# A change to a kernel

A Trainium2 kernel in Tile for eight cores. Each change is traced through the code before it is run; then its result is given, and at the end why.

## The inputs

From the reference program:

~~~python
kernel_name = 'mk_sandwich_d1_jaxref_r8_123417'
~~~

The reference program's inputs, by name, type and shape, before any split over the cores:

~~~text
L0_attn_X: bfloat16 [2, 1024, 128]
L0_attn_Wq: bfloat16 [128, 128]
L0_attn_Wv: bfloat16 [128, 128]
L0_attn_q_norm_w: bfloat16 [16, 8]
L0_attn_v_norm_w: bfloat16 [16, 8]
L0_ffn_Wqkv: bfloat16 [6, 128, 3072]
L0_ffn_q_scale: bfloat16 [6, 64]
L0_ffn_k_scale: bfloat16 [6, 64]
L0_ffn_Wo: bfloat16 [6, 1024, 128]
L0_ffn_ln_g: bfloat16 [6, 128]
L0_ffn_ln_b: bfloat16 [6, 128]
L0_ffn_W1: bfloat16 [6, 128, 682]
L0_ffn_b1: bfloat16 [6, 682]
L0_ffn_W2: bfloat16 [6, 341, 128]
L0_ffn_b2: bfloat16 [6, 128]
~~~

## The kernel

This version passes the check below. Parts that the changes do not touch are left out, as marked.

~~~python
import math
import ml_dtypes
import numpy as np
import concourse.bass as bass
from concourse import mybir
BF = mybir.dt.bfloat16
F32 = mybir.dt.float32
ALU = mybir.AluOpType
ACTF = mybir.ActivationFunctionType
AX = mybir.AxisListType
NCORES = 8
DEPTH = 6
T = 256
HALO = 32
NP = 8
INNER = 341
SET_EXP = "natural_log_exp_and_others"
SET_GELU = "gelu_and_others"
C24 = float(2.0**24)
def input_shard_spec():
    return {"L0_attn_X": ("core_a", ("core_b", "hbm"), None)}
def _consts():
# ... lines 23 to 27 left out
    base = (half + 0.4 * 64) / (1.4 * 64)
    sgn = np.where(d < 32, 1.0, -1.0)
    c = {}
    c["ident"] = np.eye(128)
    c["cmat"] = np.eye(128) - 1.0 / 128
    c["odiv"] = np.full((128, 128), 1.0 / 128)
    c["perm"] = np.eye(128)[p ^ 32]
    c["oblk"] = (p[:, None] // 64 == np.arange(2)[None]).astype(float)
    c["ow"] = np.stack([(p[:, None] // 32 == 2 * (p[None] // 64) + wl) for wl in range(2)], 1).astype(float).reshape(128, 256)
    c["ndelta"] = -(p[:, None] % 32 == np.arange(32)[None]).astype(float)
    s16 = np.zeros((128, 8, 16))
    sbt = np.zeros((128, 8, 128))
    for j in range(8):
        for par in range(2):
            s16[64 * par : 64 * par + 64, j, 2 * j + par] = 1.0
            sbt[2 * j + par, j, 64 * par : 64 * par + 64] = 1.0
    c["s16"] = s16.reshape(128, 128)
    c["sbt"] = sbt.reshape(128, 1024)
    c["sel"] = np.repeat((p[:, None] == np.arange(DEPTH)[None]).astype(float)[:, :, None], 130, 2).reshape(128, -1)
    c["tri"] = (p[:, None] <= p[None]).astype(float)
    c["bm"] = (p[:, None] // 8 == np.arange(16)[None]).astype(float)
    def tab(t, sign_pow, mul):
        tr = (t - 112.0)[None]
        sc = base[:, None] ** (sign_pow * tr / 16.0)
        ang = theta[:, None] * tr
        return np.stack([np.cos(ang) * sc * mul, np.sin(ang) * sc * sgn[:, None] * mul], 1).reshape(128, -1)
    c["bq"] = tab(np.arange(0.0, T), 1.0, 8.0 * 4096)
    c["bk"] = tab(np.arange(-HALO * 1.0, T), -1.0, 4096.0)
    NEG = -1.0e30
    i = (p % 32)[:, None]
    kk = np.arange(64)[None]
    c["msA"] = np.where((kk >= i) & (kk <= i + 32), 0.0, NEG)
    kt = (p % 64)[:, None]
    it = np.arange(32)[None]
    mt = np.where((kt >= it) & (kt <= it + 32), 0.0, NEG)
    c["mtA"] = np.repeat(mt[:, None], 2, 1).reshape(128, 64)
    off, cols, arrs = {}, 0, []
    first = ("ident", "tri", "bm")
    for k, v in [(k, c[k]) for k in first] + [(k, v) for k, v in c.items() if k not in first]:
        off[k] = (cols, v.shape[1])
        cols += v.shape[1]
        arrs.append(v)
    main = np.concatenate(arrs, 1).astype(ml_dtypes.bfloat16)
    ms_first = np.where((p[:, None] < 32) & (kk < 32), NEG, c["msA"])
    mt_first = np.repeat(mt[:, None], 2, 1)
    mt_first[:, 0] = np.where(p[:, None] < 32, NEG, mt_first[:, 0])
    rank = []
    for r in range(NCORES):
        first = r % 4 == 0
        ms = ms_first if first else c["msA"]
        mtb = mt_first.reshape(128, 64) if first else c["mtA"]
        flag = np.full((128, 1), 0.0 if first else 1.0)
        pm = np.zeros((128, 8))
        for q in range(NCORES):
            if q // 4 == r // 4 and q < r:
                pm[:, q] = 1.0
        rank.append(np.concatenate([ms, mtb, flag, pm, np.zeros((128, 1))], 1))
    rank = np.stack(rank).astype(ml_dtypes.bfloat16)
    return main, off, rank, np.eye(128, dtype=np.float32)
HOP = {"PE": 200, "ACT": 150, "DVE": 150, "POOL": 140, "NET": 50}
class _Val:
    def __init__(self, tag=None):
        self.tag, self.ap, self.writers, self.refs = tag, None, [], 0
class _Op:
    __slots__ = ("eng", "cost", "fn", "alts", "deps", "succ", "vals", "prio", "left", "ready", "fin", "mode", "idx", "bonus", "pen", "tab")
class _Sched:
    def __init__(self, slots, idle_pe):
        self.ops, self.slots, self.bonus, self.idle_pe, self.pen = [], slots, 0, idle_pe, {}
    def op(self, eng, cost, fn, r=(), w=(), after=(), mode=0, alts=(), tab=0):
        o = _Op()
        o.eng, o.cost, o.fn, o.mode, o.idx, o.bonus = eng, cost, fn, mode, len(self.ops), self.bonus
        o.pen, o.tab = self.pen, tab
        o.alts = [(eng, cost, fn), *alts] if alts else ()
        o.deps, o.succ, o.vals = set(), [], list(dict.fromkeys([*r, *w]))
        for v in r:
            o.deps.update(v.writers)
        for v in w:
            if v.tag is not None:
                o.deps.update(v.writers)
            v.writers.append(o)
        o.deps.update(after)
        for v in o.vals:
            v.refs += 1
        self.ops.append(o)
        return o
# ... lines 113 to 176 left out
def _act(n):
    return 93 + 0.77 * n
def _dve(n, fast=False):
    return 68 + (0.52 if fast else 1.04) * n
def _pe(k, n):
    return k * max(30, 0.517 * n)
def kernel(tc, ins, outs):
    from contextlib import ExitStack
    nc = tc.nc
    V, S, G, PE = nc.vector, nc.scalar, nc.gpsimd, nc.tensor
# ... lines 187 to 190 left out
    NM = main_np.shape[1]
    NEARLY = 272
    NR = rank_np.shape[2]
    groups = [list(range(NCORES))]
    with ExitStack() as es:
        cp = es.enter_context(tc.sbuf_pool(name="cp", bufs=1))
        wp = es.enter_context(tc.sbuf_pool(name="wp", bufs=1))
        sp = es.enter_context(tc.sbuf_pool(name="sp", bufs=1))
        es1 = es.enter_context(ExitStack())
        pp = es1.enter_context(tc.psum_pool(name="pp", bufs=8))
        def ps(name="ps", dt=F32, n=512):
            return pp.tile([128, n], dt, name=name, tag="ps")
        gath = cp.tile([128, 8, 8], F32, name="gath")
        evx = [cp.tile([128, 8, 33], BF, name=f"evx{i}") for i in range(DEPTH)]
        evy = [cp.tile([128, 8, 2], BF, name=f"evy{i}") for i in range(DEPTH)]
        eo = cp.tile([128, 8, 256], BF, name="eo")
        cc = es.enter_context(
            tc.collective(
                replica_groups=groups,
                shared_outs=[gath[:], eo[:]] + [e[:] for e in evx] + [e[:] for e in evy],
                sems=2 + 2 * DEPTH,
            )
        )
        def gather(dst, src, k):
            inc = cc.remote_dma_broadcast_einops(dst, src, remote_sem=cc.sems[k], repeat="R p f -> S p R f")
            cc.wait_inc(cc.sems[k], inc, acquire=[dst])
        pid_s = nc.sync.partition_id()
        pid_v = nc.vector.partition_id()
        prev_v = nc.vector.snap((pid_v + 7) % 8)
        ET = mybir.EngineType
        ctrl = es.enter_context(ExitStack())
        ctrl.enter_context(tc.manual_schedule(engines={ET.PE, ET.Activation, ET.DVE, ET.Pool, ET.SP}))
        pre = [S.preload_act_table_set(SET_EXP)]
        x0 = cp.tile([128, 2, 128], BF, name="x0")
        nc.sync.dma_start(out=x0[:], in_=ins["L0_attn_X"].rearrange("o (t p) d -> p (o t) d", p=128))
        wqv = cp.tile([128, 2, 128], BF, name="wqv")
        nc.scalar.dma_start(out=wqv[:, 0, :], in_=ins["L0_attn_Wq"][:, :])
        nc.scalar.dma_start(out=wqv[:, 1, :], in_=ins["L0_attn_Wv"][:, :])
        cm = cp.tile([128, NM], BF, name="cm")
        nc.sync.dma_start(out=cm[:, 0:NEARLY], in_=main_d[:, 0:NEARLY])
        qvw = cp.tile([128, 2, 128], BF, name="qvw")
        nc.sync.dma_start(out=qvw[:, 0, :], in_=ins["L0_attn_q_norm_w"].rearrange("h d -> (h d)").partition_broadcast(128))
        nc.sync.dma_start(out=qvw[:, 1, :], in_=ins["L0_attn_v_norm_w"].rearrange("h d -> (h d)").partition_broadcast(128))
        rk = cp.tile([128, NR], BF, name="rk")
        nc.sync.dma_start(out=rk[:], in_=rank_d[bass.ds(pid_s, 1), :, :].rearrange("o p f -> p (o f)"))
        identf = cp.tile([128, 128], F32, name="identf")
        nc.sync.dma_start(out=identf[:], in_=identf_d[:, :])
        NV = 11 * 128
        rows = cp.tile([128, NV], BF, name="rows")
        G.memset(rows[:], 0.0)
        wqkv = [wp.tile([128, 3072], BF, name=f"wqkv{i}") for i in range(DEPTH)]
        wo = [wp.tile([128, 8, 128], BF, name=f"wo{i}") for i in range(DEPTH)]
        w1 = [wp.tile([128, 2, 384], BF, name=f"w1{i}") for i in range(DEPTH)]
        w2 = [wp.tile([128, 3, 128], BF, name=f"w2{i}") for i in range(DEPTH)]
# ... lines 245 to 256 left out
        for i in range(DEPTH):
            if i:
                nc.sync.dma_start(out=wqkv[i][:], in_=ins["L0_ffn_Wqkv"][i])
            nc.sync.dma_start(out=wo[i][:], in_=ins["L0_ffn_Wo"][i].rearrange("(j p) n -> p j n", p=128))
            nc.sync.dma_start(out=w1[i][:, 0, 0:341], in_=ins["L0_ffn_W1"][i, :, 0:341])
            nc.sync.dma_start(out=w1[i][:, 1, 0:341], in_=ins["L0_ffn_W1"][i, :, 341:682])
            nc.sync.dma_start(out=w2[i][:, 0:2, :], in_=ins["L0_ffn_W2"][i, 0:256].rearrange("(j p) n -> p j n", p=128))
            nc.sync.dma_start(out=w2[i][0:85, 2, :], in_=ins["L0_ffn_W2"][i, 256:341])
        def C(k, lo=0, hi=None):
            o, n = off[k]
            return cm[:, o + lo : o + (n if hi is None else hi)]
        ident = C("ident")
        bmA = C("bm")
        msB = rk[:, 0:64]
        mtB = rk[:, 64:128]
        eps = cp.tile([128, 2], F32, name="eps")
        V.memset(eps[:, 0:1], 1e-5)
        V.memset(eps[:, 1:2], 1e-8)
        rkf = cp.tile([128, 16], F32, name="rkf")
        flag = rkf[:, 0:1]
        pm = rkf[:, 1:9]
        def expact(*a, **k):
            return S.activation(*a, **k)
        def rsqrt(out, in_, scale=1.0, bias=None, tmp_shape=None, tag="rs"):
            t = sp.tile(tmp_shape, F32, name="rst" + tag)
            expact(t[:], in_, ACTF.Ln, scale=scale, **({} if bias is None else {"bias": bias}))
            expact(out, t[:], ACTF.Exp, scale=-0.5)
        def layernorm_nat(src, dst, mv_name):
            mv = sp.tile([128, 2, 2], F32, name="mv" + mv_name)
            for t in range(2):
                st = sp.tile([128, 6], F32, name=f"st{t}" + mv_name)
                V.bn_stats(st[:], src[t])
                V.bn_aggr(mv[:, t, :], st[:])
            rs = sp.tile([128, 2, 1], F32, name="rs" + mv_name)
            rsqrt(rs[:], mv[:, :, 1:2], bias=eps[:, 0:1], tmp_shape=[128, 2, 1], tag="ln" + mv_name)
            for t in range(2):
                V.tensor_scalar(dst[t], src[t], mv[:, t, 0:1], rs[:, t, :], op0=ALU.subtract, op1=ALU.mult)
        kn = cp.tile([128, 2, 128], BF, name="kn")
        tps = pp.tile([128, 4, 128], BF, name="tps", tag="ps")
        for t in range(2):
            PE.transpose(tps[:, 2 + t, :], wqv[:, t, :], ident)
        layernorm_nat([x0[:, t, :] for t in range(2)], [kn[:, t, :] for t in range(2)], "a")
        for t in range(2):
            PE.transpose(tps[:, t, :], kn[:, t, :], ident)
        tsb = cp.tile([128, 4, 128], BF, name="tsb")
        S.copy(tsb[:], tps[:])
        kq = cp.tile([128, 2, 128], BF, name="kq")
        G.tensor_tensor(kq[:], kn[:], qvw[:, 0, :].unsqueeze(1).to_broadcast([128, 2, 128]), op=ALU.mult)
        qv = ps("qv")
        for t in range(2):
            PE.matmul(qv[:, 256 * t : 256 * t + 256], tsb[:, t, :], tsb[:, 2:4, :], start=True, stop=True)
        sq = sp.tile([128, 512], F32, name="sq0")
        S.square(sq[:], qv[:])
        bmv = sp.tile([128, 16, 8], F32, name="bmv")
        G.tensor_tensor(bmv[:], bmA.unsqueeze(2).to_broadcast([128, 16, 8]), qvw[:, 1, :].rearrange("p (h e) -> p h e", e=8), op=ALU.mult)
        ss0 = sp.tile([128, 64], F32, name="ss0")
        V.tensor_reduce(ss0[:], sq[:].rearrange("p (g e) -> p g e", e=8), axis=AX.X, op=ALU.add)
        rr0 = sp.tile([128, 64], F32, name="rr0")
        rsqrt(rr0[:], ss0[:], scale=0.125, bias=eps[:, 1:2], tmp_shape=[128, 64], tag="rms")
        kw = cp.tile([128, 2, 16, 8, 8], BF, name="kw")
        for t in range(2):
            E = V if t == 0 else G
            E.tensor_tensor(
                kw[:, t],
                kq[:, t, :].rearrange("p (h d) -> p h d", d=8).unsqueeze(3).to_broadcast([128, 16, 8, 8]),
                qvw[:, 1, :].rearrange("p (h e) -> p h e", e=8).unsqueeze(2).to_broadcast([128, 16, 8, 8]),
                op=ALU.mult,
            )
        qvn = cp.tile([128, 2, 256], BF, name="qvn")
        V.tensor_tensor(qvn[:].rearrange("p t (g e) -> p (t g) e", e=8), qv[:].rearrange("p (g e) -> p g e", e=8), rr0[:].unsqueeze(2).to_broadcast([128, 64, 8]), op=ALU.mult)
        sps = ps("sps")
        for t in range(2):
            PE.matmul(sps[:, 128 * t : 128 * t + 128], kq[:, t, :], qvn[:, t, 128:256], start=True, stop=True)
        kv = cp.tile([128, 2, 16, 8, 8], BF, name="kv")
        def mkv(t):
            V.tensor_tensor(kv[:, t], kw[:, t], qvn[:, t, 128:256].rearrange("p (h e) -> p h e", e=8).unsqueeze(2).to_broadcast([128, 16, 8, 8]), op=ALU.mult)
        mkv(0)
        sm = sp.tile([128, 2, 16, 8], F32, name="sm")
        V.tensor_tensor(sm[:], sps[:, 0:256].rearrange("p (t h e) -> p t h e", t=2, e=8), bmv[:].unsqueeze(1).to_broadcast([128, 2, 16, 8]), op=ALU.mult)
        sc = cp.tile([128, 2, 8], F32, name="sc")
        V.tensor_reduce(sc[:], sm[:].rearrange("p t h e -> p t e h"), axis=AX.X, op=ALU.add)
        send0 = cp.tile([128, 8], F32, name="send0")
        V.tensor_tensor(send0[:], sc[:, 0, :], sc[:, 1, :], op=ALU.add)
        gather(gath[:], send0[:], 0)
        qtp = pp.tile([128, 2, 128], BF, name="qtp", tag="ps")
        for t in range(2):
            PE.transpose(qtp[:, t, :], qvn[:, t, 0:128], ident)
        qT = cp.tile([128, 2, 128], BF, name="qT")
        S.copy(qT[:], qtp[:])
        oloc = cp.tile([128, 2, 128], F32, name="oloc")
        for t in range(2):
# ... lines 348 to 352 left out
            for hh in range(2):
                pr = sp.tile([128, 64, 8], F32, name=f"pr{hh}")
                V.tensor_tensor(pr[:], css[hh][:].rearrange("p (g e) -> p g e", e=8), qvn[:, t, 64 * hh : 64 * hh + 64].unsqueeze(2).to_broadcast([128, 64, 8]), op=ALU.mult)
                V.tensor_reduce(
                    oloc[:, t, 64 * hh : 64 * hh + 64].rearrange("p (h e) -> p h e", e=8),
                    pr[:].rearrange("p (h d) e -> p h e d", d=8),
                    axis=AX.X,
                    op=ALU.add,
                )
                if t == 0 and hh == 0:
                    mkv(1)
        wu = ps("wu")
        def warm_up(k):
            for _ in range(k):
                PE.matmul(wu[:, 0:256], ident, cm[:, 0:256], start=True, stop=True, skip_group_check=True)
        warm_up(24)
        V.tensor_copy(rkf[:, 0:9], rk[:, 128:137])
        gm = sp.tile([128, 8, 8], F32, name="gm")
        V.tensor_tensor(gm[:], gath[:], pm.unsqueeze(2).to_broadcast([128, 8, 8]), op=ALU.mult)
        car = sp.tile([128, 2, 8], F32, name="car")
        V.tensor_reduce(car[:, 0, :], gm[:].rearrange("p r e -> p e r"), axis=AX.X, op=ALU.add)
        V.tensor_tensor(car[:, 1, :], car[:, 0, :], sc[:, 0, :], op=ALU.add)
        cb = sp.tile([128, 2, 16, 8], BF, name="cb")
        V.tensor_tensor(cb[:], bmA.unsqueeze(1).unsqueeze(3).to_broadcast([128, 2, 16, 8]), car[:].unsqueeze(2).to_broadcast([128, 2, 16, 8]), op=ALU.mult)
        ocp = ps("ocp")
        for t in range(2):
            PE.matmul(ocp[:, 128 * t : 128 * t + 128], qT[:, t, :], cb[:, t].rearrange("p h e -> p (h e)"), start=True, stop=True)
        warm_up(24)
        osum = sp.tile([128, 2, 128], F32, name="osum")
        V.tensor_tensor(osum[:], ocp[:, 0:256].rearrange("p (t c) -> p t c", t=2), oloc[:], op=ALU.add)
        oln = sp.tile([128, 2, 128], F32, name="oln")
        layernorm_nat([osum[:, t, :] for t in range(2)], [oln[:, t, :] for t in range(2)], "b")
        x1 = cp.tile([128, 2, 128], F32, name="x1")
        V.tensor_tensor(x1[:], oln[:], x0[:], op=ALU.add)
        xin = sp.tile([128, 2, 128], F32, name="xin")
        vt = cp.tile([128, 11, DEPTH], F32, name="vt")
        vps = pp.tile([128, 11, 8], BF, name="vps", tag="ps")
        for c in range(6, 11):
            PE.transpose(vps[:, c, 0:DEPTH], rows[0:DEPTH, 128 * c : 128 * c + 128], ident[0:DEPTH, 0:DEPTH])
        S.copy(vt[:, 6:11, :], vps[:, 6:11, 0:DEPTH])
        layernorm_nat([x1[:, t, :] for t in range(2)], [xin[:, t, :] for t in range(2)], "c")
        xtp = ps("xtp")
        for t in range(2):
            PE.transpose(xtp[:, 128 * t : 128 * t + 128], xin[:, t, :], identf[:])
        XT0 = cp.tile([128, T], F32, name="XT0")
        V.tensor_copy(XT0[:], xtp[:, 0:256])
        ctrl.close()
        CH = [128, 128, 85]
        es1.close()
        pb = es.enter_context(tc.psum_pool(name="pb", bufs=1))
        banks = [pb.tile([128, 512], F32, name=f"bank{k}") for k in range(8)]
        warm = banks.pop()
        def idle_pe():
            PE.matmul(warm[:], ident, cm[:, 0:512], start=True, stop=True, skip_group_check=True)
        def many(tag, n, shape, dt=BF):
            return [cp.tile(shape, dt, name=f"{tag}_{k}") for k in range(n)]
        sch = _Sched(
            {
                "ps": banks,
                "qb": many("qb", 6, [128, 512]),
                "sq": many("sq", 8, [128, 512]),
                "t12": many("t12", 8, [128, 2, 512]),
                "ssb": many("ssb", 6, [128, 16], F32),
                "lt": many("lt", 6, [128, 16], F32),
                "rn": many("rn", 6, [128, 16]),
                "rbs": many("rbs", 5, [128, 512]),
                "m": many("m", 4, [128, 8], F32),
                "dm": many("dm", 4, [128, 8, 32]),
                "pt": many("pt", 4, [128, 512]),
                "rd": many("rd", 4, [128, 8]),
                "oT": many("oT", 4, [128, 512]),
                "csq": many("csq", 2, [128, 130]),
                "rst": many("rst", 2, [128, 130], F32),
                "rsf": many("rsf", 2, [128, 130], F32),
                "xh": many("xh", 2, [128, 130], F32),
                "xn": many("xn", 2, [128, 130]),
                "gl": many("gl", 2, [128, 390], F32),
                "hT": many("hT", 2, [128, 390]),
                "qt": many("qt", 2, [128, 2 * T]),
                "kt": many("kt", 2, [128, 2 * HALO + 2 * T]),
            },
            idle_pe,
        )
        op = sch.op
        Val = _Val
        XSt = many("XS", 2, [128, HALO + T + 2])
        YSt = many("YS", 2, [128, T + 2])
        XTt = many("XT", 2, [128, T], F32)
        YTt = many("YT", 2, [128, T], F32)
        KHt = many("KH", 2, [128, NP, HALO + T])
        QHt = many("QH", 2, [128, NP, T])
        V2t = many("V2", 3, [128, 2, 1024])
        for t_ in XSt:
            G.memset(t_[0:64, HALO + T : HALO + T + 2], 0.0)
        for t_ in YSt:
            G.memset(t_[0:64, T : T + 2], 0.0)
            V.memset(t_[64:128, T : T + 2], 0.0)
        def layer(i, XT, vXA, vXB):
            XS, YS, YT, KH, QH, XN = XSt[i % 2], YSt[i % 2], YTt[i % 2], KHt[i % 2], QHt[i % 2], XTt[i % 2]
            vA, vB, vh = Val(), Val(), Val()
            for lo, hi, src, dst in ((129, T, vXA, vA), (0, 129, vXB, vB)):
                op("ACT", _act(hi - lo), lambda lo=lo, hi=hi: S.copy(XS[0:64, HALO + lo : HALO + hi], XT[0:64, lo:hi]), r=[src], w=[dst])
                op("DVE", 140, lambda lo=lo, hi=hi: V.tensor_copy(XS[64:128, HALO + lo + 1 : HALO + hi + 1], XT[64:128, lo:hi]), r=[src], w=[dst])
            vev = Val()
            vev2 = Val()
            def sendx():
                gather(evx[i][:], XS[:, HALO + T - HALO : HALO + T + 1], 2 + 2 * i)
            op("POOL", 60, sendx, r=[vA], w=[vev])
            op("NET", 1500, lambda: None, r=[vev], w=[vev2])
            def halo():
                V.tensor_scalar(XS[0:64, 0:32], evx[i][0:64, bass.ds(prev_v, 1), 0:32].rearrange("p o f -> p (o f)"), flag[0:64], None, op0=ALU.mult)
                V.tensor_scalar(XS[64:128, 0:33], evx[i][64:128, bass.ds(prev_v, 1), 0:33].rearrange("p o f -> p (o f)"), flag[64:128], None, op0=ALU.mult)
# ... lines 465 to 467 left out
                def mk(E, tb_=tb_, cn=cn, col=col):
                    return lambda: E.tensor_scalar(tb_.ap[:], C(cn), vt[:, col, i : i + 1], None, op0=ALU.mult)
                op("POOL", 3 * n, mk(G), w=[tb_], alts=[("DVE", _dve(n, True) + 60, mk(V))])
            vH = {}
            VA, VB = V2t[(2 * i) % 3], V2t[(2 * i + 1) % 3]
            def qk(kind, lo, n, xdeps, g):
# ... lines 474 to 477 left out
                N = hp * n
# ... lines 479 to 481 left out
                for h0 in range(0, NP, hp):
                    pj, qb, sq, t12 = Val("ps"), Val("qb"), Val("sq"), Val("t12")
                    def proj(pj=pj, h0=h0):
                        for j in range(hp):
                            c0 = wofs + 128 * (h0 + j)
                            PE.matmul(pj.ap[:, j * n : j * n + n], wqkv[i][:, c0 : c0 + 128], rhs, start=True, stop=True)
                    op("PE", _pe(hp, n), proj, r=xdeps, w=[pj])
                    op("ACT", _act(N), lambda qb=qb, pj=pj: S.copy(qb.ap[:, 0:N], pj.ap[:, 0:N]), r=[pj], w=[qb], alts=[("DVE", _dve(N), lambda qb=qb, pj=pj: V.tensor_copy(qb.ap[:, 0:N], pj.ap[:, 0:N]))])
                    op("POOL", 2.1 * N + 50, lambda qb=qb, sq=sq: G.tensor_tensor(sq.ap[:, 0:N], qb.ap[:, 0:N], qb.ap[:, 0:N], op=ALU.mult), r=[qb], w=[sq], alts=[("DVE", _dve(N, True), lambda qb=qb, sq=sq: V.tensor_tensor(sq.ap[:, 0:N], qb.ap[:, 0:N], qb.ap[:, 0:N], op=ALU.mult)), ("ACT", _act(N) + 40, lambda qb=qb, sq=sq: S.square(sq.ap[:, 0:N], qb.ap[:, 0:N]))])
                    def mt12(E, t12=t12, qb=qb):
                        if kind == "q":
                            tv = qt.ap[:].rearrange("p (a t) -> p a t", a=2)
                        else:
                            tv = kt.ap[:].rearrange("p (a t) -> p a t", a=2)
                        E.tensor_tensor(
                            t12.ap[:, :, 0:N].rearrange("p a (j n) -> p a j n", n=n),
                            qb.ap[:, 0:N].rearrange("p (j n) -> p j n", n=n).unsqueeze(1).to_broadcast([128, 2, hp, n]),
                            tv[:, :, tb + lo : tb + lo + n].unsqueeze(2).to_broadcast([128, 2, hp, n]),
                            op=ALU.mult,
                        )
                    op("DVE", _dve(2 * N, True), lambda mt12=mt12: mt12(V), r=[qb, qt if kind == "q" else kt], w=[t12], alts=[("POOL", 4.2 * N + 60, lambda mt12=mt12: mt12(G))])
                    def mss(sq=sq, h0=h0):
                        for j in range(hp):
                            jj = h0 + j
                            PE.matmul(ss.ap[0:n, 2 * jj : 2 * jj + 2], sq.ap[:, j * n : j * n + n], C("oblk"), start=True, stop=True, skip_group_check=True)
                    op("PE", 190, mss, r=[sq], w=[ss])
                    us.append((h0, t12))
                ssb, lt, rn = Val("ssb"), Val("lt"), Val("rn")
                op("DVE", 85, lambda: V.tensor_scalar(ssb.ap[0:n], ss.ap[0:n, 0:16], 1e-24, None, op0=ALU.max), r=[ss], w=[ssb])
                op("ACT", 107, lambda: expact(lt.ap[0:n], ssb.ap[0:n], ACTF.Ln, scale=C24), r=[ssb], w=[lt], tab=1)
                op("ACT", 107, lambda: expact(rn.ap[0:n], lt.ap[0:n], ACTF.Exp, scale=-0.5), r=[lt], w=[rn], tab=1)
                for h0, t12 in us:
                    rb, rbs, rot = Val("ps"), Val("rbs"), Val("ps")
                    def mrb(rb=rb, h0=h0):
                        for j in range(hp):
                            for par in range(2):
                                h = 2 * (h0 + j) + par
                                PE.matmul(rb.ap[64 * par : 64 * par + 64, j * n : j * n + n], rn.ap[0:n, h : h + 1].to_broadcast([n, 64]), ident[0:n, 0:n], start=True, stop=True, skip_group_check=True)
                    op("PE", _pe(hp, n) + 105, mrb, r=[rn], w=[rb])
                    op("ACT", _act(N), lambda rb=rb, rbs=rbs: S.copy(rbs.ap[:, 0:N], rb.ap[:, 0:N]), r=[rb], w=[rbs], alts=[("DVE", _dve(N), lambda rb=rb, rbs=rbs: V.tensor_copy(rbs.ap[:, 0:N], rb.ap[:, 0:N]))])
                    def mrot(rot=rot, t12=t12):
                        PE.matmul(rot.ap[:, 0:N], ident, t12.ap[:, 0, 0:N], start=True, stop=False)
                        PE.matmul(rot.ap[:, 0:N], C("perm"), t12.ap[:, 1, 0:N], start=False, stop=True)
                    op("PE", _pe(2, N) + 40, mrot, r=[t12, rbs], w=[rot])
                    vo = Val()
                    def fin(rot=rot, rbs=rbs, h0=h0):
                        V.tensor_tensor(
                            dst[:, h0 : h0 + hp, tb + lo : tb + lo + n],
                            rot.ap[:, 0:N].rearrange("p (j n) -> p j n", n=n),
                            rbs.ap[:, 0:N].rearrange("p (j n) -> p j n", n=n),
                            op=ALU.mult,
                        )
# ... lines 534 to 537 left out
            wv = wqkv[i][:, 2048:3072]
            def vproj(ph, V2):
                vs = []
                for wl in range(2):
                    c0 = 128 * ph + 32 * wl
                    for hf in range(2):
                        vp, vv = Val("ps"), Val()
                        op("PE", 290, lambda vp=vp, c0=c0, hf=hf: PE.matmul(vp.ap[:], XS[:, c0 : c0 + 128], wv[:, 512 * hf : 512 * hf + 512], start=True, stop=True), r=xh if ph == 0 else xd, w=[vp])
                        dst = V2[:, wl, 512 * hf : 512 * hf + 512]
                        op("ACT", _act(512), lambda vp=vp, dst=dst: S.copy(dst, vp.ap[:]), r=[vp], w=[vv], alts=[("DVE", _dve(512), lambda vp=vp, dst=dst: V.tensor_copy(dst, vp.ap[:]))])
                        vs.append(vv)
                return vs
            def attn(ph, V2, vs, qd, kd):
                q0 = 128 * ph
                ms = C("msA") if ph else msB
                mt = C("mtA") if ph else mtB
                vq = [*qd, *kd]
                pr = [slice(0, 64), slice(64, 128)]
                s_, m, dm, st, pt, den, rd = ([Val(t) for _ in range(2)] for t in ("ps", "m", "dm", "ps", "pt", "ps", "rd"))
                def msc():
                    for par in range(2):
                        PE.matmul(s_[par].ap[:], ident, ms.unsqueeze(1).to_broadcast([128, 8, 64]), start=True, stop=False, skip_group_check=True)
                    for j in range(NP):
                        for w in range(4):
                            for par in range(2):
                                c = q0 + 32 * w
                                PE.matmul(s_[par].ap[32 * w : 32 * w + 32, 64 * j : 64 * j + 64], QH[pr[par], j, c : c + 32], KH[pr[par], j, c : c + 64], start=False, stop=True, skip_group_check=True)
                op("PE", 1000, msc, r=vq, w=s_, mode=1)
                for par in range(2):
                    op("DVE", 598, lambda par=par: V.tensor_reduce(m[par].ap[:], s_[par].ap[:].rearrange("p (j k) -> p j k", k=64), axis=AX.X, op=ALU.max), r=[s_[par]], w=[m[par]])
                    def mdm(E, par=par):
                        return lambda: E.tensor_tensor(dm[par].ap[:], m[par].ap[:].unsqueeze(2).to_broadcast([128, 8, 32]), C("ndelta").unsqueeze(1).to_broadcast([128, 8, 32]), op=ALU.mult)
                    op("POOL", 570, mdm(G), r=[m[par]], w=[dm[par]], alts=[("DVE", _dve(256), mdm(V))])
                def mst():
                    sv = [v.ap[:].rearrange("p (j w t) -> p j w t", j=8, w=2) for v in st]
                    for par in range(2):
                        PE.matmul(st[par].ap[:], ident, mt.unsqueeze(1).to_broadcast([128, 8, 64]), start=True, stop=False, skip_group_check=True)
                    for par in range(2):
                        for wl in range(2):
                            PE.matmul(sv[par][:, :, wl, :], C("ow", 128 * wl, 128 * wl + 128), dm[par].ap[:], start=False, stop=False, skip_group_check=True)
                    for j in range(NP):
                        for wl in range(2):
                            for g in range(2):
                                for par in range(2):
                                    c = q0 + 64 * g + 32 * wl
                                    PE.matmul(sv[par][64 * g : 64 * g + 64, j, wl, :], KH[pr[par], j, c : c + 64], QH[pr[par], j, c : c + 32], start=False, stop=True, skip_group_check=True)
                op("PE", 1900, mst, r=[*dm, *vq], w=st, mode=1)
                for par in range(2):
                    op("ACT", _act(512), lambda par=par: expact(pt[par].ap[:], st[par].ap[:], ACTF.Exp), r=[st[par]], w=[pt[par]], tab=1)
                    def mden(par=par):
                        for jp in range(4):
                            PE.matmul(den[par].ap[:, 2 * jp : 2 * jp + 2], pt[par].ap[:, 128 * jp : 128 * jp + 128], C("oblk"), start=True, stop=True)
                    op("PE", 140, mden, r=[pt[par]], w=[den[par]])
                    def mrd(par=par):
                        with nc.allow_low_precision("softmax weights are bf16"):
                            V.reciprocal(rd[par].ap[:], den[par].ap[:, 0:8])
                    op("DVE", 115, mrd, r=[den[par]], w=[rd[par]])
                yp = Val("ps")
                rb, rbs, ov, oT = ([Val(t) for _ in range(2)] for t in ("ps", "rbs", "ps", "oT"))
                def mav():
                    for j in range(NP):
                        for wl in range(2):
                            for par in range(2):
                                for g in range(2):
                                    c = 64 * j + 32 * wl
                                    h = 64 * (2 * j + par)
                                    PE.matmul(ov[g].ap[64 * par : 64 * par + 64, c : c + 32], V2[pr[g], wl, h : h + 64], pt[par].ap[pr[g], c : c + 32], start=True, stop=True, skip_group_check=True)
                for g in range(2):
                    def mrb(g=g):
                        for jp in range(4):
                            for par in range(2):
                                PE.matmul(rb[g].ap[64 * par : 64 * par + 64, 128 * jp : 128 * jp + 128], rd[par].ap[:, 2 * jp + g : 2 * jp + g + 1].to_broadcast([128, 64]), ident, start=True, stop=True)
# ... lines 610 to 613 left out
                    op("DVE", _dve(512), lambda g=g: V.tensor_tensor(oT[g].ap[:], ov[g].ap[:], rbs[g].ap[:], op=ALU.mult), r=[ov[g], rbs[g]], w=[oT[g]])
                    def mwo(g=g):
                        for j in range(NP):
                            PE.matmul(yp.ap[:, 64 * g : 64 * g + 64], wo[i][:, j, :], oT[g].ap[:, 64 * j : 64 * j + 64], start=(j == 0), stop=(j == NP - 1), skip_group_check=True)
                    op("PE", _pe(8, 64), mwo, r=[oT[g]], w=[yp])
                vy = Val()
                op("DVE", _dve(128), lambda: V.tensor_tensor(YT[:, q0 : q0 + 128], yp.ap[:, 0:128], XT[:, q0 : q0 + 128], op=ALU.add), r=[yp], w=[vy])
                vys = Val()
                op("ACT", _act(128), lambda: S.copy(YS[0:64, q0 : q0 + 128], YT[0:64, q0 : q0 + 128]), r=[vy], w=[vys])
                op("DVE", 140, lambda: V.tensor_copy(YS[64:128, q0 + 1 : q0 + 129], YT[64:128, q0 : q0 + 128]), r=[vy], w=[vys])
                return vy, vys
            VA, VB = V2t[(2 * i) % 3], V2t[(2 * i + 1) % 3]
# ... lines 626 to 645 left out
            op("DVE", 90, lambda: V.tensor_scalar(YS[64:128, 0:1], evy[i][64:128, bass.ds(prev_v, 1), 0:1].rearrange("p o f -> p (o f)"), flag[64:128], None, op0=ALU.mult), r=[vs2], w=[vyh])
            def ffn(lo, n, deps):
# ... lines 648 to 654 left out
                op("DVE", _dve(n), lambda: V.tensor_tensor(xf.ap[:, 0:n], cps.ap[:, 0:n], rsf.ap[:, 0:n], op=ALU.mult), r=[cps, rsf], w=[xf])
                op("DVE", _dve(n) + 60, lambda: V.tensor_scalar(xn.ap[:, 0:n], xf.ap[:, 0:n], vt[:, 6, i : i + 1], vt[:, 7, i : i + 1], op0=ALU.mult, op1=ALU.add), r=[xf], w=[xn])
                gp, ap_, gl, hT, zp = (Val(t) for t in ("ps", "ps", "gl", "hT", "ps"))
                sel = C("sel", 130 * i, 130 * i + n)
                def mw1(dst, part):
                    def f():
                        for c in range(3):
                            o_ = 384 * part + 128 * c
                            PE.matmul(dst.ap[:, n * c : n * c + n], rows[:, o_ : o_ + 128], sel, start=True, stop=False, skip_group_check=True)
                            PE.matmul(dst.ap[:, n * c : n * c + n], w1[i][:, part, 128 * c : 128 * c + 128], xn.ap[:, 0:n], start=False, stop=True, skip_group_check=True)
                    return f
# ... lines 666 to 668 left out
                def back():
                    pre[0] = S.preload_act_table_set(SET_EXP)
                op("ACT", 1283, back, after=[og], tab=-1)
                op("DVE", _dve(3 * n), lambda: V.tensor_tensor(hT.ap[:, 0 : 3 * n], ap_.ap[:, 0 : 3 * n], gl.ap[:, 0 : 3 * n], op=ALU.mult), r=[ap_, gl], w=[hT])
                def mw2():
                    PE.matmul(zp.ap[:, 0:n], rows[:, 1024:1152], sel, start=True, stop=False)
                    for c in range(3):
                        PE.matmul(zp.ap[:, 0:n], w2[i][0 : CH[c], c, :], hT.ap[0 : CH[c], n * c : n * c + n], start=False, stop=(c == 2))
                op("PE", _pe(4, n), mw2, r=[hT], w=[zp])
                vo = Val()
                op("DVE", _dve(n), lambda: V.tensor_tensor(XN[:, lo : lo + n], zp.ap[:, 0:n], YT[:, lo : lo + n], op=ALU.add), r=[zp, vyA, vyB] if lo == 0 else [zp, vyA], w=[vo])
# ... lines 680 to 685 left out
            vNB = ffn(0, 129, [vysA, vysB, vyh])
            return XN, vNA, vNB
        XTc, vNA, vNB = XT0, Val(), Val()
        for i in range(DEPTH):
            XTc, vNA, vNB = layer(i, XTc, vNA, vNB)
        with tc.manual_schedule(engines={ET.PE, ET.Activation, ET.DVE, ET.Pool}):
            sch.run()
        xt_last = XTc
        otp = banks[0]
        for t in range(2):
            PE.transpose(otp[:, 128 * t : 128 * t + 128], xt_last[:, 128 * t : 128 * t + 128], identf[:])
        xo = sp.tile([128, 2, 128], F32, name="xo")
        V.tensor_copy(xo[:].rearrange("p t d -> p (t d)"), otp[:, 0:256])
        yo = sp.tile([128, 2, 128], F32, name="yo")
        layernorm_nat([xo[:, t, :] for t in range(2)], [yo[:, t, :] for t in range(2)], "d")
        ob = cp.tile([128, 256], BF, name="ob")
        V.tensor_tensor(ob[:], yo[:].rearrange("p t d -> p (t d)"), x1[:].rearrange("p t d -> p (t d)"), op=ALU.add)
        gather(eo[:], ob[:], 1)
        od = outs[0].rearrange("b l d -> (b l) d").rearrange("(r t p) d -> p r t d", r=8, t=2, p=128)
        nc.sync.dma_start(out=od, in_=eo[:].rearrange("p r (t d) -> p r t d", t=2))
~~~

## The check

Each version is built for the chip and then run in the instruction-level simulator with its race detector on. The run must end, and the outputs must be finite and agree with the reference within bounds. A version can fail by a data race, a semaphore race, a deadlock, NaN or inf, wrong values, a read of memory that it has not written, or a refusal by the build. The simulator fills memory that was never written with NaN and refuses most reads of bytes that still belong to an earlier tile. Tile gives a tile its slot at its first write; tiles of one tag take their slots in the order in which the code first writes them, while other ready work may be reordered; a deadlock over slots is found when the kernel is built.

## Change 1, to the kernel above

~~~diff
--- before.py
+++ after.py
@@ -33,7 +33,6 @@
     c["odiv"] = np.full((128, 128), 1.0 / 128)
     c["perm"] = np.eye(128)[p ^ 32]
     c["oblk"] = (p[:, None] // 64 == np.arange(2)[None]).astype(float)
-    c["ow"] = np.stack([(p[:, None] // 32 == 2 * (p[None] // 64) + wl) for wl in range(2)], 1).astype(float).reshape(128, 256)
     c["ndelta"] = -(p[:, None] % 32 == np.arange(32)[None]).astype(float)
     s16 = np.zeros((128, 8, 16))
     sbt = np.zeros((128, 8, 128))
@@ -57,10 +56,18 @@
     i = (p % 32)[:, None]
     kk = np.arange(64)[None]
     c["msA"] = np.where((kk >= i) & (kk <= i + 32), 0.0, NEG)
-    kt = (p % 64)[:, None]
-    it = np.arange(32)[None]
-    mt = np.where((kt >= it) & (kt <= it + 32), 0.0, NEG)
-    c["mtA"] = np.repeat(mt[:, None], 2, 1).reshape(128, 64)
+    def lw(wl, first):
+        a = np.zeros((128, 2, 64))
+        b0, b1 = (0, 64) if wl == 0 else (64, 0)
+        for g in range(2):
+            a[b0 + 32 * g : b0 + 32 * g + 32, g, :] = 1.0
+            tq, kk_ = np.arange(32)[:, None], np.arange(64)[None]
+            bad = (kk_ < tq) | (kk_ > tq + 32)
+            if first and wl == 0 and g == 0:
+                bad = bad | (kk_ < 32)
+            a[b1 : b1 + 32, g, :] = np.where(bad, -NEG, 0.0)
+        return a.reshape(128, 128)
+    c["lw0"], c["lw1"] = lw(0, False), lw(1, False)
     off, cols, arrs = {}, 0, []
     first = ("ident", "tri", "bm")
     for k, v in [(k, c[k]) for k in first] + [(k, v) for k, v in c.items() if k not in first]:
@@ -69,13 +76,11 @@
         arrs.append(v)
     main = np.concatenate(arrs, 1).astype(ml_dtypes.bfloat16)
     ms_first = np.where((p[:, None] < 32) & (kk < 32), NEG, c["msA"])
-    mt_first = np.repeat(mt[:, None], 2, 1)
-    mt_first[:, 0] = np.where(p[:, None] < 32, NEG, mt_first[:, 0])
     rank = []
     for r in range(NCORES):
         first = r % 4 == 0
         ms = ms_first if first else c["msA"]
-        mtb = mt_first.reshape(128, 64) if first else c["mtA"]
+        mtb = lw(0, first)
         flag = np.full((128, 1), 0.0 if first else 1.0)
         pm = np.zeros((128, 8))
         for q in range(NCORES):
@@ -208,7 +213,7 @@
             tc.collective(
                 replica_groups=groups,
                 shared_outs=[gath[:], eo[:]] + [e[:] for e in evx] + [e[:] for e in evy],
-                sems=2 + 2 * DEPTH,
+                sems=3 + 2 * DEPTH,
             )
         )
         def gather(dst, src, k):
@@ -268,7 +273,7 @@
         ident = C("ident")
         bmA = C("bm")
         msB = rk[:, 0:64]
-        mtB = rk[:, 64:128]
+        lwB = rk[:, 64:192]
         eps = cp.tile([128, 2], F32, name="eps")
         V.memset(eps[:, 0:1], 1e-5)
         V.memset(eps[:, 1:2], 1e-8)
@@ -281,12 +286,14 @@
             t = sp.tile(tmp_shape, F32, name="rst" + tag)
             expact(t[:], in_, ACTF.Ln, scale=scale, **({} if bias is None else {"bias": bias}))
             expact(out, t[:], ACTF.Exp, scale=-0.5)
-        def layernorm_nat(src, dst, mv_name):
+        def layernorm_nat(src, dst, mv_name, hook=None):
             mv = sp.tile([128, 2, 2], F32, name="mv" + mv_name)
             for t in range(2):
                 st = sp.tile([128, 6], F32, name=f"st{t}" + mv_name)
                 V.bn_stats(st[:], src[t])
                 V.bn_aggr(mv[:, t, :], st[:])
+            if hook:
+                hook()
             rs = sp.tile([128, 2, 1], F32, name="rs" + mv_name)
             rsqrt(rs[:], mv[:, :, 1:2], bias=eps[:, 0:1], tmp_shape=[128, 2, 1], tag="ln" + mv_name)
             for t in range(2):
@@ -313,7 +320,8 @@
         V.tensor_reduce(ss0[:], sq[:].rearrange("p (g e) -> p g e", e=8), axis=AX.X, op=ALU.add)
         rr0 = sp.tile([128, 64], F32, name="rr0")
         rsqrt(rr0[:], ss0[:], scale=0.125, bias=eps[:, 1:2], tmp_shape=[128, 64], tag="rms")
-        kw = cp.tile([128, 2, 16, 8, 8], BF, name="kw")
+        V2t = [cp.tile([128, 2, 1024], BF, name=f"V2_{k}") for k in range(3)]
+        kw = V2t[2][:].rearrange("p t (h d e) -> p t h d e", h=16, d=8)
         for t in range(2):
             E = V if t == 0 else G
             E.tensor_tensor(
@@ -327,7 +335,7 @@
         sps = ps("sps")
         for t in range(2):
             PE.matmul(sps[:, 128 * t : 128 * t + 128], kq[:, t, :], qvn[:, t, 128:256], start=True, stop=True)
-        kv = cp.tile([128, 2, 16, 8, 8], BF, name="kv")
+        kv = V2t[1][:].rearrange("p t (h d e) -> p t h d e", h=16, d=8)
         def mkv(t):
             V.tensor_tensor(kv[:, t], kw[:, t], qvn[:, t, 128:256].rearrange("p (h e) -> p h e", e=8).unsqueeze(2).to_broadcast([128, 16, 8, 8]), op=ALU.mult)
         mkv(0)
@@ -366,7 +374,7 @@
             for _ in range(k):
                 PE.matmul(wu[:, 0:256], ident, cm[:, 0:256], start=True, stop=True, skip_group_check=True)
         warm_up(24)
-        V.tensor_copy(rkf[:, 0:9], rk[:, 128:137])
+        V.tensor_copy(rkf[:, 0:9], rk[:, 192:201])
         gm = sp.tile([128, 8, 8], F32, name="gm")
         V.tensor_tensor(gm[:], gath[:], pm.unsqueeze(2).to_broadcast([128, 8, 8]), op=ALU.mult)
         car = sp.tile([128, 2, 8], F32, name="car")
@@ -390,12 +398,21 @@
         for c in range(6, 11):
             PE.transpose(vps[:, c, 0:DEPTH], rows[0:DEPTH, 128 * c : 128 * c + 128], ident[0:DEPTH, 0:DEPTH])
         S.copy(vt[:, 6:11, :], vps[:, 6:11, 0:DEPTH])
-        layernorm_nat([x1[:, t, :] for t in range(2)], [xin[:, t, :] for t in range(2)], "c")
+        x1tp = ps("x1tp")
+        for t in range(2):
+            PE.transpose(x1tp[:, 128 * t : 128 * t + 128], x1[:, t, :], identf[:])
+        x1T = sp.tile([128, T], F32, name="x1T")
+        x1s = cp.tile([128, T], F32, name="x1s")
+        layernorm_nat([x1[:, t, :] for t in range(2)], [xin[:, t, :] for t in range(2)], "c", hook=lambda: V.tensor_copy(x1T[:], x1tp[:, 0:T]))
         xtp = ps("xtp")
         for t in range(2):
             PE.transpose(xtp[:, 128 * t : 128 * t + 128], xin[:, t, :], identf[:])
         XT0 = cp.tile([128, T], F32, name="XT0")
         V.tensor_copy(XT0[:], xtp[:, 0:256])
+        x1sp = ps("x1sp")
+        for t in range(2):
+            PE.transpose(x1sp[:, 128 * t : 128 * t + 128], x1T[:, t:T:2], identf[:])
+        V.tensor_copy(x1s[:], x1sp[:, 0:T])
         ctrl.close()
         CH = [128, 128, 85]
         es1.close()
@@ -417,7 +434,8 @@
                 "rn": many("rn", 6, [128, 16]),
                 "rbs": many("rbs", 5, [128, 512]),
                 "m": many("m", 4, [128, 8], F32),
-                "dm": many("dm", 4, [128, 8, 32]),
+                "d0": many("d0", 4, [128, 8, 32]),
+                "d1": many("d1", 4, [128, 8, 32]),
                 "pt": many("pt", 4, [128, 512]),
                 "rd": many("rd", 4, [128, 8]),
                 "oT": many("oT", 4, [128, 512]),
@@ -435,13 +453,17 @@
         )
         op = sch.op
         Val = _Val
+        for wl in range(2):
+            for t_ in sch.slots[f"d{wl}"]:
+                r_ = 64 - 64 * wl
+                G.memset(t_[r_ : r_ + 64], 0.0)
+                G.tensor_copy(t_[r_ : r_ + 32], C("ndelta")[r_ : r_ + 32].unsqueeze(1).to_broadcast([32, 8, 32]))
         XSt = many("XS", 2, [128, HALO + T + 2])
         YSt = many("YS", 2, [128, T + 2])
         XTt = many("XT", 2, [128, T], F32)
         YTt = many("YT", 2, [128, T], F32)
         KHt = many("KH", 2, [128, NP, HALO + T])
         QHt = many("QH", 2, [128, NP, T])
-        V2t = many("V2", 3, [128, 2, 1024])
         for t_ in XSt:
             G.memset(t_[0:64, HALO + T : HALO + T + 2], 0.0)
         for t_ in YSt:
@@ -500,24 +522,27 @@
                             op=ALU.mult,
                         )
                     op("DVE", _dve(2 * N, True), lambda mt12=mt12: mt12(V), r=[qb, qt if kind == "q" else kt], w=[t12], alts=[("POOL", 4.2 * N + 60, lambda mt12=mt12: mt12(G))])
-                    def mss(sq=sq, h0=h0):
+                    us.append((h0, t12, sq))
+                def mss():
+                    for h0, _, sq in us:
                         for j in range(hp):
                             jj = h0 + j
                             PE.matmul(ss.ap[0:n, 2 * jj : 2 * jj + 2], sq.ap[:, j * n : j * n + n], C("oblk"), start=True, stop=True, skip_group_check=True)
-                    op("PE", 190, mss, r=[sq], w=[ss])
-                    us.append((h0, t12))
+                op("PE", 290, mss, r=[u[2] for u in us], w=[ss])
                 ssb, lt, rn = Val("ssb"), Val("lt"), Val("rn")
                 op("DVE", 85, lambda: V.tensor_scalar(ssb.ap[0:n], ss.ap[0:n, 0:16], 1e-24, None, op0=ALU.max), r=[ss], w=[ssb])
                 op("ACT", 107, lambda: expact(lt.ap[0:n], ssb.ap[0:n], ACTF.Ln, scale=C24), r=[ssb], w=[lt], tab=1)
                 op("ACT", 107, lambda: expact(rn.ap[0:n], lt.ap[0:n], ACTF.Exp, scale=-0.5), r=[lt], w=[rn], tab=1)
-                for h0, t12 in us:
-                    rb, rbs, rot = Val("ps"), Val("rbs"), Val("ps")
-                    def mrb(rb=rb, h0=h0):
+                rbv = [Val("ps") for _ in us]
+                def mrb():
+                    for (h0, _, _), rb in zip(us, rbv):
                         for j in range(hp):
                             for par in range(2):
                                 h = 2 * (h0 + j) + par
                                 PE.matmul(rb.ap[64 * par : 64 * par + 64, j * n : j * n + n], rn.ap[0:n, h : h + 1].to_broadcast([n, 64]), ident[0:n, 0:n], start=True, stop=True, skip_group_check=True)
-                    op("PE", _pe(hp, n) + 105, mrb, r=[rn], w=[rb])
+                op("PE", len(us) * _pe(hp, n) + 105, mrb, r=[rn], w=rbv)
+                for (h0, t12, _), rb in zip(us, rbv):
+                    rbs, rot = Val("rbs"), Val("ps")
                     op("ACT", _act(N), lambda rb=rb, rbs=rbs: S.copy(rbs.ap[:, 0:N], rb.ap[:, 0:N]), r=[rb], w=[rbs], alts=[("DVE", _dve(N), lambda rb=rb, rbs=rbs: V.tensor_copy(rbs.ap[:, 0:N], rb.ap[:, 0:N]))])
                     def mrot(rot=rot, t12=t12):
                         PE.matmul(rot.ap[:, 0:N], ident, t12.ap[:, 0, 0:N], start=True, stop=False)
@@ -550,10 +575,11 @@
             def attn(ph, V2, vs, qd, kd):
                 q0 = 128 * ph
                 ms = C("msA") if ph else msB
-                mt = C("mtA") if ph else mtB
+                lws = [C("lw0") if ph else lwB, C("lw1")]
                 vq = [*qd, *kd]
                 pr = [slice(0, 64), slice(64, 128)]
-                s_, m, dm, st, pt, den, rd = ([Val(t) for _ in range(2)] for t in ("ps", "m", "dm", "ps", "pt", "ps", "rd"))
+                s_, m, st, pt, den, rd = ([Val(t) for _ in range(2)] for t in ("ps", "m", "ps", "pt", "ps", "rd"))
+                dm = [[Val("d0"), Val("d1")] for _ in range(2)]
                 def msc():
                     for par in range(2):
                         PE.matmul(s_[par].ap[:], ident, ms.unsqueeze(1).to_broadcast([128, 8, 64]), start=True, stop=False, skip_group_check=True)
@@ -561,27 +587,27 @@
                         for w in range(4):
                             for par in range(2):
                                 c = q0 + 32 * w
-                                PE.matmul(s_[par].ap[32 * w : 32 * w + 32, 64 * j : 64 * j + 64], QH[pr[par], j, c : c + 32], KH[pr[par], j, c : c + 64], start=False, stop=True, skip_group_check=True)
+                                r_ = 64 * (w % 2) + 32 * (w // 2)
+                                PE.matmul(s_[par].ap[r_ : r_ + 32, 64 * j : 64 * j + 64], QH[pr[par], j, c : c + 32], KH[pr[par], j, c : c + 64], start=False, stop=True, skip_group_check=True)
                 op("PE", 1000, msc, r=vq, w=s_, mode=1)
                 for par in range(2):
                     op("DVE", 598, lambda par=par: V.tensor_reduce(m[par].ap[:], s_[par].ap[:].rearrange("p (j k) -> p j k", k=64), axis=AX.X, op=ALU.max), r=[s_[par]], w=[m[par]])
-                    def mdm(E, par=par):
-                        return lambda: E.tensor_tensor(dm[par].ap[:], m[par].ap[:].unsqueeze(2).to_broadcast([128, 8, 32]), C("ndelta").unsqueeze(1).to_broadcast([128, 8, 32]), op=ALU.mult)
-                    op("POOL", 570, mdm(G), r=[m[par]], w=[dm[par]], alts=[("DVE", _dve(256), mdm(V))])
+                    for wl in range(2):
+                        def mdm(E, par=par, wl=wl):
+                            h_ = slice(64 * wl, 64 * wl + 64)
+                            return lambda: E.tensor_tensor(dm[par][wl].ap[h_], m[par].ap[h_].unsqueeze(2).to_broadcast([64, 8, 32]), C("ndelta")[h_].unsqueeze(1).to_broadcast([64, 8, 32]), op=ALU.mult)
+                        op("POOL", 570, mdm(G), r=[m[par]], w=[dm[par][wl]], alts=[("DVE", _dve(256), mdm(V))])
                 def mst():
                     sv = [v.ap[:].rearrange("p (j w t) -> p j w t", j=8, w=2) for v in st]
-                    for par in range(2):
-                        PE.matmul(st[par].ap[:], ident, mt.unsqueeze(1).to_broadcast([128, 8, 64]), start=True, stop=False, skip_group_check=True)
-                    for par in range(2):
-                        for wl in range(2):
-                            PE.matmul(sv[par][:, :, wl, :], C("ow", 128 * wl, 128 * wl + 128), dm[par].ap[:], start=False, stop=False, skip_group_check=True)
-                    for j in range(NP):
-                        for wl in range(2):
+                    for wl in range(2):
+                        for par in range(2):
+                            PE.matmul(sv[par][:, :, wl, :], lws[wl], dm[par][wl].ap[:], start=True, stop=False, skip_group_check=True)
+                        for j in range(NP):
                             for g in range(2):
                                 for par in range(2):
                                     c = q0 + 64 * g + 32 * wl
                                     PE.matmul(sv[par][64 * g : 64 * g + 64, j, wl, :], KH[pr[par], j, c : c + 64], QH[pr[par], j, c : c + 32], start=False, stop=True, skip_group_check=True)
-                op("PE", 1900, mst, r=[*dm, *vq], w=st, mode=1)
+                op("PE", 1400, mst, r=[*dm[0], *dm[1], *vq], w=st, mode=1)
                 for par in range(2):
                     op("ACT", _act(512), lambda par=par: expact(pt[par].ap[:], st[par].ap[:], ACTF.Exp), r=[st[par]], w=[pt[par]], tab=1)
                     def mden(par=par):
@@ -693,13 +719,17 @@
         xt_last = XTc
         otp = banks[0]
         for t in range(2):
-            PE.transpose(otp[:, 128 * t : 128 * t + 128], xt_last[:, 128 * t : 128 * t + 128], identf[:])
-        xo = sp.tile([128, 2, 128], F32, name="xo")
-        V.tensor_copy(xo[:].rearrange("p t d -> p (t d)"), otp[:, 0:256])
+            PE.transpose(otp[:, 128 * t : 128 * t + 128], xt_last[:, t:T:2], identf[:])
         yo = sp.tile([128, 2, 128], F32, name="yo")
-        layernorm_nat([xo[:, t, :] for t in range(2)], [yo[:, t, :] for t in range(2)], "d")
+        layernorm_nat([otp[:, 128 * t : 128 * t + 128] for t in range(2)], [yo[:, t, :] for t in range(2)], "d")
         ob = cp.tile([128, 256], BF, name="ob")
-        V.tensor_tensor(ob[:], yo[:].rearrange("p t d -> p (t d)"), x1[:].rearrange("p t d -> p (t d)"), op=ALU.add)
-        gather(eo[:], ob[:], 1)
-        od = outs[0].rearrange("b l d -> (b l) d").rearrange("(r t p) d -> p r t d", r=8, t=2, p=128)
-        nc.sync.dma_start(out=od, in_=eo[:].rearrange("p r (t d) -> p r t d", t=2))
+        od = outs[0].rearrange("b l d -> (b l) d").rearrange("(r p t) d -> p r (t d)", r=8, t=2, p=128)
+        for hf in range(2):
+            h_ = slice(64 * hf, 64 * hf + 64)
+            V.tensor_tensor(ob[h_], yo[h_].rearrange("p t d -> p (t d)"), x1s[h_], op=ALU.add)
+        for hf in range(2):
+            h_ = slice(64 * hf, 64 * hf + 64)
+            gather(eo[h_], ob[h_], 1 if hf == 0 else 2 + 2 * DEPTH)
+        for hf in range(2):
+            h_ = slice(64 * hf, 64 * hf + 64)
+            (nc.sync if hf == 0 else nc.scalar).dma_start(out=od[h_], in_=eo[h_])
~~~

### Trace

1. Hunks in order.
 - `_consts` drops `ow`, `mtA` and `mt_first`, and adds `lw0`, `lw1` (128 columns each). The rank row holds `lw(0, first)`.
 - Collective semaphores go from 14 to 15; `mtB` becomes `lwB`.
 - `layernorm_nat` gains a hook.
 - `kw`, `kv` become views of `V2t[2]`, `V2t[1]`, and `V2t` is created earlier.
 - The `rkf` source moves to 192:201.
 - New tiles are `x1tp`, `x1T`, `x1s`, `x1sp`.
 - Tag `dm` splits into `d0`, `d1`, with constant halves preset on Pool.
 - `mss` and `mrb` are merged per `qk` call.
 - `msc` output rows are permuted, `mdm` is split by half, and `mst` has one opening matmul per `wl`.
 - The tail uses tokens 2p+t, reads `otp` in place, and does two half gathers and two stores.

2. Constant columns. Main loses 256+64 and gains 256. `first` still puts `ident`, `tri`, `bm` at the front: 128+128+16 = 272 = `NEARLY`. Rank width is 64+128+1+8+1 = 202. Flag is at 192 and pm at 193..200, so `rk[:, 192:201]` gives nine columns: flag in `rkf` 0, pm in 1..8. `lwB = rk[:, 64:192]` is exactly the 128 columns of `lw`.

3. Does the fused matmul give the old −max plus mask? For wl=0, b0=0 and b1=64. Weight rows 32g..32g+31 hold 1 in columns 64g..64g+63. `d0` rows 0..63 hold −m·(p%32==t). Output row 64g+k at (j,t) thus receives −m[32g+t, j]. The producer `r_ = 64*(w%2)+32*(w//2)` puts w=0 at row 0 and w=2 at row 32, which is 32g for wl=0. For wl=1, b0=64; w=1 goes to 64 and w=3 to 96, matching 64+32g. The maxima meet the right queries.

4. Mask rows. For wl=0, weight rows 64..95 hold 1e30 where `bad`, and `d0` rows 64..95 hold −(p%32==t), so the product is −1e30 where k<t or k>t+32. That is the complement of the old `mt`. Rows 96..127 are zero on both sides. For the first rank, the additional `kk_ < 32` at wl=0, g=0 equals the old `mt_first[:, 0]` on p<32. Products 1e30·0 are 0, so no NaN arises. `ms` depends on p%32 apart from `ms_first` rows 0..31, and w=0 still sits at rows 0..31.

5. Is every byte of a `d0`/`d1` slot written before `mst` reads all 128 rows? The preset has `r_ = 64 - 64*wl`: 64 for `d0`, 0 for `d1`. It zeroes 64 rows and copies `ndelta` into 32 of them, for all four slots. `mdm` writes `h_` = 0:64 for `d0` and 64:128 for `d1`, the other half, so reuse never overwrites the constants. Presets are issued before `sch.run()`. Pool touches SBUF only; in the DVE alternative the two inputs both start at partition 64·wl, so the Vector hang condition for different quadrants is not reached.

6. PSUM bits in `mst`. The Trainium skill's PSUM page says `first_mm` clears bits for the whole 2 KiB bank in the written quadrants, keeping data. Two opens now hit the same bank. Does the second break the first group? `wl` is outermost: for wl=0, both opens run, then j=0..7, g, par accumulate 32 score matmuls; only then does wl=1 open. wl=0 columns are never accumulated into again, and their data survives. The wl=1 open sets bits on columns 64j+32..64j+63 in all quadrants, where its 32 scores then add. Output [128,8,32] matches the moving shape, 256 columns. The two `par` row tiles use separate banks.

7. Merged `mss`/`mrb`. `ss.ap[0:n]` limits n to 128 and the slots limit hp·n to 512, so n=128 with hp=4 gives `us` of two entries. The closure reads `us` only in run, when complete. `mrb` takes two banks of seven at once; each `rb` is freed by its copy, and `rot` needs one more. `sq` has eight slots: a stall would need eight incomplete calls holding one each, more than a layer's few chunks. The allocator in `run` is left out, as is the definition of hp, so this rests on the counts.

8. `V2t` reuse. 2·16·8·8 = 2·1024, so the views fit. `kw` is written on V and G and read by `mkv`; `kv` is read in partly unseen prologue lines. Layer 0 uses `V2t[0]` and `V2t[1]`; the first rewrite comes from `vproj`, issued after all prologue reads, on the same tracked tiles, so the cross-engine WAR is covered by generated waits. Space falls: −8 KiB for `kw`/`kv`, −1 for `xo`, +2 for slots, +2 for `x1T`/`x1s`.

9. Prologue transposes. `x1tp[:, 128t:]` is fp32 from fp32 `x1` with `identf`. The hook copies it into `x1T` after the stats, and `x1sp` reads `x1T[:, t:T:2]`, 128 columns. Column 2p+t goes to row p, so `x1s[p, 128t+d]` is token 2p+t. With eight rotating banks, `x1tp`, `xtp`, `x1sp` reuse banks whose last readers stand earlier in program order. PE waits on the hook copy, which waits only on the earlier transposes; no cycle appears.

10. Tail. `otp[p, 128t+d]` is also token 2p+t; stats and `tensor_scalar` read one PSUM tensor each, which Vector may do. Could V read t=0 while PE writes t=1 in that bank? Generated dependencies are per bank within the tensor, and `banks[0]` is one tensor. The output view `(r p t) d -> p r (t d)` is contiguous over 256 and matches `ob`.

11. Half gathers. Semaphore 1 serves half 0 and 14 half 1; layers use up to 2+2·5+1 = 13, and 15 are declared. Each half has its own increments and its own acquire on `eo[h_]`. In each gather core r writes slot r in rows of one half only, while the sync store reads rows 0:64 and the scalar store 64:128. Disjoint partitions, each store after its own acquire.

12. Weighing: no fault was found. The riskiest new access is the second `start=True` in a shared bank, closed by `for wl in range(2):` enclosing all of a half's accumulation. Residual risk is the unseen slot allocator with the two-bank `mrb`. The forecast is a pass.

Verdict before the run: it passes the check (chance of passing: 85 in 100).

### Result

The version passed the check.

## Why change 1 passed

A near version produced NaN or inf:

~~~text
concourse.bass_interp.WorkerFailure: Worker process crashed during simulation: 7 (exit code 1)
Worker 7 raised bass_rust.NonfiniteError: dt.float32@bank5_433_set:[[512, 128], [1, 512]]_acted has 1 nonfinite elements, 0.00152587890625%
~~~

From that version to this one:

~~~diff
--- before.py
+++ after.py
@@ -600,9 +600,8 @@
                 def mst():
                     sv = [v.ap[:].rearrange("p (j w t) -> p j w t", j=8, w=2) for v in st]
-                    for par in range(2):
-                        for wl in range(2):
+                    for wl in range(2):
+                        for par in range(2):
                             PE.matmul(sv[par][:, :, wl, :], lws[wl], dm[par][wl].ap[:], start=True, stop=False, skip_group_check=True)
-                    for j in range(NP):
-                        for wl in range(2):
+                        for j in range(NP):
                             for g in range(2):
                                 for par in range(2):
~~~

The version holds at the point where two opening matmuls share one PSUM bank. `PE.matmul(sv[par][:, :, wl, :], lws[wl], dm[par][wl].ap[:], start=True, ...)` runs for wl=0 and wl=1 into the same bank `st[par]`. The Trainium skill's PSUM page gives the rule: a `first_mm` matmul clears the written bits of the whole 2 KiB bank in the quadrants it writes, leaves the data, and a later matmul without it overwrites where the bit is clear.

Here `for wl in range(2):` encloses the openings and the score loop. All wl=0 scores are added before the wl=1 opening clears their bits, and those columns are not accumulated into again.

In the near version all openings came first, so wl=1's opening cleared wl=0's bits. Each wl=0 score matmul then replaced mask minus maximum by the raw score. The next step is `expact(pt[par].ap[:], st[par].ap[:], ACTF.Exp)`, with no shift and no mask. The message reports a nonfinite element in a float32 tile `bank5_433_set` marked `_acted`; one in 65536 fits a [128, 512] bank. The message names no instruction; likely it is this Exp overflowing on a large raw score.

On a chip. No chip run of this version is shown, and a pass in the simulator leaves that open.

The trace in hindsight. The forecast was right. Step 6 decided it: it stated the bank-wide clear and closed it with `wl` outermost, and the near version shows the failure of the other order.

The count in step 7 holds: a call of n=128 and hp=4 has two `sq` entries, both read by one `mss`, so a call still waiting for its second slot holds one, and eight such calls are needed to fill the eight.

Steps 7 and 8 leaned on left-out lines (hp, the allocator in `run`, the prologue readers of `kv`). The build settled slot allocation, and the pass settles the `V2t` reuse for this run in the simulator only.

To carry over. When one PSUM bank is opened by more than one `start=True` matmul over the same quadrants, check that every accumulation of the earlier group is issued before the later opening, even if their columns are disjoint.
